# A change to a kernel

A Trainium2 kernel in raw Bass. Each change is traced through the code before it is run; then its result is given, and at the end why.

## The inputs

The reference program's inputs, by name, type and shape:

~~~text
x: float32 [16, 256, 256]
ctx_1024: float32 [16, 256, 256]
mask_BxS2_bk1: bool [16, 256]
L0_attn_A: float32 [64, 64]
L0_attn_Bm: float32 [256, 64]
L0_attn_W_imp: float32 [256, 64]
L0_attn_W_router: float32 [64, 256]
L0_attn_compress: float32 [64, 256, 128]
L0_attn_K: float32 [8192, 128]
L0_attn_V: float32 [8192, 256]
L0_xattn_Wq: float32 [256, 1024]
L0_xattn_Wkv: float32 [256, 2048]
L0_xattn_Wo: float32 [1024, 256]
L0_xattn_bo: float32 [256]
L0_ffn_controller: float32 [256, 32, 4]
L0_ffn_f1: float32 [256, 32, 4, 32]
L0_ffn_bias: float32 [32, 4, 32]
L0_ffn_f2: float32 [32, 4, 32, 256]
~~~

## The kernel

This version passes the check below. Parts that the changes do not touch are left out, as marked.

~~~python
from contextlib import ExitStack
import numpy as np
import concourse.bass as bass
from concourse import mybir
F32 = mybir.dt.float32
F32R = mybir.dt.float32r
U32 = mybir.dt.uint32
U8 = mybir.dt.uint8
ALU = mybir.AluOpType
ACT = mybir.ActivationFunctionType
AX = mybir.AxisListType.X
P = 128
B, S, D = 16, 256, 256
KT = D // P
TT = S // P
SD = 64
NC = 64
# ... lines 18 to 24 left out
GT = 32
SLOTS = 128
F = 32
NG = B * S // GT
NT = B * S // P
NQ = SLOTS // 4
# ... lines 31 to 38 left out
CB = 512
CH = 2048
NCH = NK // CH
PER = CH // CB
# ... lines 43 to 50 stand in the diff
    cross, mid, prep, out = (0 <= c + n < B for n in (0, 1, 3, -1))
    jobs = []
    if cross:
        jobs += [("K", c, j) for j in range(4)]
    if out:
        jobs += [("WO", c - 1, t) for t in range(TT)]
    if cross:
# ... lines 58 to 60 left out
    if cross:
        jobs += [("PV", c, j) for j in range(NP // 2)]
# ... lines 63 to 68 stand in the diff
    rsc = nc.dram_tensor("den_scratch", [4, 2, 4, S], F32, kind="Internal").ap()
    scd = nc.dram_tensor("shared_compress", [B * KT, P * R], F32, kind="Internal").ap()
    x2d = nc.dram_tensor("x2_scratch", [B * S, D], F32, kind="Internal").ap()
    with ExitStack() as ctx:
        names = {}
        def sem(name):
            if name not in names:
                names[name] = ctx.enter_context(nc.semaphore(name))
            return names[name]
        def sb(stack, name, shape, dt=F32):
            return stack.enter_context(nc.sbuf_tensor(name, shape, dt))
# ... lines 80 to 91 stand in the diff
        neghalf = sb(ctx, "neghalf", [P, 2])
        main = ctx.enter_context(ExitStack())
        kh, kl = sb(main, "keysT_hi", [P, NK], F32R), sb(main, "keysT_lo", [P, NK], F32R)
        wh, wl = sb(main, "wqkv_hi", [P, 3, KT, INNER], F32R), sb(main, "wqkv_lo", [P, 3, KT, INNER], F32R)
        wo = sb(main, "wo", [P, NP, D])
        bob = sb(main, "bo_bcast", [P, D])
# ... lines 98 to 149 left out
        ag2 = sb(work, "ln2_aggr", [P, TT, 2])
        ve2 = sb(work, "ln2_var", [P, TT])
        rs2 = sb(work, "ln2_rstd", [P, TT])
        x1 = [sb(work, f"x1_{i}", [P, TT, D]) for i in range(2)]
# ... lines 154 to 158 left out
        vv = sb(work, "v", [P, KT, INNER])
        ex = [sb(work, f"exp{i}", [P, KT, S]) for i in range(NEX)]
# ... lines 161 to 196 stand in the diff
        def need(eng, name, v):
            if v > 0:
                eng.wait_ge(sem(name), v)
        def job_bank(key):
            return pp[JOB[key] % 2]
        def job_free(eng, key):
            need(eng, f"proj_free{JOB[key] % 2}", JOB[key] // 2)
        def job_full(eng, key):
            need(eng, f"proj_full{JOB[key] % 2}", JOB[key] // 2 + 1)
        def job_done(eng, key):
            need(eng, f"proj_free{JOB[key] % 2}", JOB[key] // 2 + 1)
# ... lines 208 to 210 left out
            return sem(f"proj_free{JOB[key] % 2}")
        def score_block(c, e):
# ... lines 213 to 218 stand in the diff
            need(eng, ("ffn2_act", "ffn2_dve")[u % 2], u // 2 + 1)
        sc_bank = [sp_[0], sp_[1], scp[0][:, 0:512], scp[0][:, 512:1024]]
# ... lines 221 to 224 left out
        def _(sp):
            for dst, src in ((pw[:, 1, :], A), (tpw[0][:, :], AT), (bmt[:, :], BmT), (wit[:, :], WimpT),
                             (pw[:, 0, :], ident[0:SD, 0:SD]), (qw[:, 0, :], ident[0:SD, 0:SD]), (idn[:, :], ident)):
                sp.dma_start(dst, src).then_inc(sem("small_in"), 16)
            for q in range(4):
                n = B * S // 4
                sp.dma_start(xTa[:, :, q * n:(q + 1) * n], xT[:, :, q * n:(q + 1) * n]).then_inc(sem("xTa_in"), 16)
            sp.dma_start(wrt[:, :, :], WrT).then_inc(sem("xTa_in"), 16)
            for n in range(5):
                sp.dma_start(cst[n][:, :], comp[:, n * 512:(n + 1) * 512]).then_inc(sem(f"comp_in{n}"), 16)
            for n in range(NCS):
                m = n + 4
                if 5 <= m < NCS:
                    sp.wait_ge(sem("comp_used"), m - 4)
                    sp.dma_start(cst[m % 5][:, :], comp[:, m * 512:(m + 1) * 512]).then_inc(sem(f"comp_in{m % 5}"), 16)
                sp.wait_ge(sem("sc_evac"), n + 1)
                sp.dma_start(scd[:, n * 512:(n + 1) * 512], scs[n % 4]).then_inc(sem(f"sc_store{n % 4}"), 16)
            for n in range(4):
                sp.wait_ge(sem(f"sc_store{n}"), 16 * NCS // 4)
            sp.wait_ge(sem("stage_split"), len(STAGES))
            sp.wait_ge(sem("stage_hi"), len(STAGES))
            sp.wait_ge(sem("main_ready"), 1)
            for c in TURNS:
                m, a, p = c + 1, c + 2, c - 1
# ... lines 249 to 255 stand in the diff
                    if a + 1 >= 0:
                        job_full(sp, ("q", a + 1, 0))
                    sp.dma_start(xt[:, :, :], xT[:, :, (a + 2) * S:(a + 3) * S]).then_inc(sem("xt_in"), 16)
                    sp.dma_start(sct[:, :, :], scd_v[a + 2]).then_inc(sem("sct_in"), 16)
# ... lines 260 to 265 stand in the diff
                        need(sp, "rden_done", n + 1)
                        sp.dma_start(rsc_v[n % 4], rden[0:P:16, :]).then_inc(sem("rden_stored"), 16)
                        sp.wait_ge(sem("rden_stored"), 16 * (n + 1))
                        need(sp, "sim_full", NP * c + 4 * h + 4)
                        for o in range(2):
                            sp.dma_start(kt[64 * o:64 * o + 64, 4 * h:4 * h + 4, :],
                                         rsc[n % 4, o].unsqueeze(0).to_broadcast([64, 4, S])).then_inc(sem(f"rb_in{h}"), 16)
# ... lines 273 to 298 stand in the diff
                return nc.tensor.matmul(o, l, r, start=start, stop=stop, skip_group_check=True)
            def mm3(o, lh, ll, rh, rl, first, last):
                mm(o, lh, rh, start=first, stop=False)
                mm(o, lh, rl, start=False, stop=False)
                return mm(o, ll, rh, start=False, stop=last)
            pe.wait_ge(sem("small_in"), 16 * 7)
            for r in range(8):
                if r:
                    pe.wait_ge(sem("pow_evac"), r)
                src, n = (pw, 1 << r) if r < 4 else (qw, 1 << (r - 4))
                m = 7 if r == 7 else n
                mm(scp[r % 2][0:SD, 0:m * SD], tpw[r][:, :], src[:, 1:1 + m, :].rearrange("p a b -> p (a b)"))
                last = mm(scp[r % 2][0:SD, 512:512 + SD], src[:, n, :], tpw[r][:, :])
# ... lines 312 to 361 left out
            mm(pp[1][0:NC, 0:B], ones[:, :], nw[:, 0, :]).then_inc(sem("pre_pe"), 1)
# ... lines 363 to 374 left out
            def score(c, e):
                n, batch, tile, r = score_block(c, e)
# ... lines 377 to 383 left out
                mm3(scb[n % 3], hi, lo, kh[:, kc], kl[:, kc], True, True).then_inc(sem("score_full"), 1)
# ... lines 385 to 409 left out
            def values(c, j):
# ... lines 411 to 424 left out
                if j % 2 == 0:
                    need(pe, "rden_done", 2 * c + j // 2)
                for k in range(KT):
                    for q in range(4):
                        last = mm(den[32 * q:32 * q + 32, :], sel[:, j % 2, :], ex[(H * c + 4 * j + q) % NEX][:, k, :],
                                  start=(j % 2 == 0 and k == 0), stop=(j % 2 == 1 and k == KT - 1))
                last.then_inc(sem("den_full"), 1)
            def shared_q(batch):
                key = ("q", batch, 0)
                need(pe, "xt_in", 16 * (batch + 1))
                need(pe, "sct_in", 16 * (batch + 1))
                job_free(pe, key)
# ... lines 437 to 442 stand in the diff
                if cross:
                    need(pe, "ctx_lo", c + 1)
                for j in range(4):
                    if cross:
                        project(("K", c, j), 1, 2 * j * P, cth, ctl)
                    score(c, j)
                for tile in range(TT):
                    if out:
                        key = ("WO", p, tile)
# ... lines 452 to 459 left out
                if cross:
                    need(pe, "x1_lo", TT * (c + 1))
                for j in range(4):
                    if cross and j == 3:
                        sims(c, 0)
                    if cross:
                        project(("Q", c, j), 0, 2 * j * P, x1h, x1l)
                    score(c, 8 + j)
                if prep:
                    shared_q(a + 1)
# ... lines 470 to 478 stand in the diff
                    values(c, NP // 2 - 1)
                if mid:
                    need(pe, "ctx_lo", m + 1)
                for j in range(4):
                    if mid:
                        key, tile, hf = ("V", m, j), j // 2, j % 2
                        job_free(pe, key)
                        for k in range(KT):
                            tc, cs = slice(tile * P, (tile + 1) * P), slice(hf * 512, (hf + 1) * 512)
                            last = mm3(job_bank(key)[:, :], cth[:, k, tc], ctl[:, k, tc], wh[:, 2, k, cs],
                                       wl[:, 2, k, cs], k == 0, k == KT - 1)
                        last.then_inc(full(key), 1)
                    score(c, 28 + j)
# ... lines 492 to 532 stand in the diff
                if q >= 2:
                    hidden_done(pe, q - 2)
                for k in range(KT):
                    for s in range(4):
                        r = slice(F * s, F * (s + 1))
                        last = mm(pp[q % 2][r, 0:NG], f1q[j % NF][:, k, i * P + F * s:i * P + F * (s + 1)], dtt[:, k, :, 4 * q + s, :], k == 0, k == KT - 1)
                last.then_inc(sem("ffn1_pe"), 1)
            def expert_out(j):
# ... lines 541 to 546 left out
                for i in range(2):
                    for k in range(KT):
                        for s in range(4):
                            r = slice(F * s, F * (s + 1))
                            c0 = s % 2 * CB + (2 * i + k) * NG
                            last = mm(set2[(2 * j + s // 2) % 3][:, c0:c0 + NG], f2q[j % NF][r, i, k * P:(k + 1) * P],
                                      hb[(2 * j + i) % 4][r, :])
                last.then_inc(sem("ffn2_pe"), 1)
            def inter_transpose(n):
                need(pe, "inter_evac", n - 2)
# ... lines 557 to 563 stand in the diff
                need(pe, "sum3", n - 1)
                for g in range(4):
# ... lines 566 to 583 stand in the diff
                    expert_in(2 * j + 3)
                if j >= 0:
# ... lines 586 to 588 left out
            for n in range(-2, NT):
                if n + 2 < NT:
# ... lines 591 to 594 left out
        def _(act):
            for n, (src, c, hi, lo) in enumerate(STAGES):
# ... lines 597 to 599 left out
                act.dma_start(stg[n % 2][:, :], src[:, c * STW:(c + 1) * STW]).then_inc(sem(f"stage_in{n % 2}"), 16)
                if n >= 1:
                    m = n - 1
                    act.wait_ge(sem(f"stage_in{m % 2}"), 16 * (m // 2 + 1))
                    nc.scalar.copy(STAGES[m][2], stg[m % 2][:, :]).then_inc(sem("stage_hi"), 1)
            m = len(STAGES) - 1
            act.wait_ge(sem(f"stage_in{m % 2}"), 16 * (m // 2 + 1))
            nc.scalar.copy(STAGES[m][2], stg[m % 2][:, :]).then_inc(sem("stage_hi"), 1)
            for dst, src in ((wo[:, :, :], Wo), (bob[:, :], bo), (cix[:, :, :], cidx), (mcu[:, :, :], mcol)):
                act.dma_start(dst, src).then_inc(sem("main_const"), 16)
# ... lines 610 to 616 left out
            for n in range(NCS):
# ... lines 618 to 620 left out
                nc.scalar.copy(scs[n % 4], sc_bank[n % 4][0:B * KT, :]).then_inc(sem("sc_evac"), 1)
# ... lines 622 to 629 left out
            def score_out(c, e):
                n, batch, tile, r = score_block(c, e)
# ... lines 632 to 637 left out
                nc.scalar.copy(srow[n // PER % 2][:, i * CB:(i + 1) * CB], scb[n % 3]).then_inc(sem("score_evac"), 1)
            def x1_hi(batch, tile):
                need(act, "x1T_pe", TT * batch + tile + 1)
                nc.scalar.copy(x1h[:, :, tile * P:(tile + 1) * P],
                               sp_[tile][:, 0:D].rearrange("p (k s) -> p k s", k=KT)).then_inc(sem("x1_hi"), 1)
            def exps(c, p):
                need(act, "sim_full", NP * c + p + 1)
                for o in range(2):
                    i = H * c + 2 * p + o
                    need(act, "den_full", (i - NEX) // 4 + 1)
                    nc.scalar.activation(ex[i % NEX][:, :, :].rearrange("p k s -> p (k s)"), sp_[o][:, :],
                                         ACT.Exp, scale=A_SCALE).then_inc(sem("exp_done"), 1)
# ... lines 650 to 655 stand in the diff
                for j in range(4):
                    if cross:
# ... lines 658 to 662 left out
                for j in range(4):
                    if cross and j == 3:
                        exps(c, 0)
                    if cross:
# ... lines 667 to 670 left out
                if prep:
                    key = ("q", a + 1, 0)
                    job_full(act, key)
                    nc.scalar.copy(qth[(a + 1) % 2][:, :], job_bank(key)[:, 0:S]).then_inc(sem("q_hi"), 1)
# ... lines 675 to 683 stand in the diff
                        need(act, "ct_in", 16 * (m + 1))
                        nc.scalar.copy(cth[:, :, :], ct[:, :, :]).then_inc(sem("ctx_hi"), 1)
                if cross:
# ... lines 687 to 691 left out
                    if 0 <= a < B and j == 1:
                        weights8(a, 0)
# ... lines 694 to 715 stand in the diff
                nc.scalar.activation(hb[q % 4][:, :], pp[q % 2][:, 0:NG], ACT.Relu, bias=fbt[:, q:q + 1])\
# ... lines 717 to 723 stand in the diff
                last.then_inc(sem("ffn2_act"), 1)
            def inter_out(n):
                need(act, "inter_pe", n + 1)
                need(act, "comb_pe", n - NI + 1)
                for i in range(2):
# ... lines 729 to 742 stand in the diff
                    hidden(2 * j + 2)
                if j >= 0:
                    expert_evac(2 * j)
            for n in range(NT):
                inter_out(n)
        @block.vector
        def _(dve):
            def after(name, ins, n):
                ins.then_inc(sem(name), 1)
                dve.wait_ge(sem(name), n)
# ... lines 753 to 767 left out
            for n in range(4):
                dve.wait_ge(sem("ba_pe"), n + 1)
                nc.vector.tensor_copy(ba[:, n // 2, 8 * (n % 2):8 * (n % 2) + 8, :].rearrange("p a b -> p (a b)"),
                                      sp_[n % 2][:, :]).then_inc(sem("ba_evac"), 1)
# ... lines 772 to 774 left out
            for n in range(4):
                dve.wait_ge(sem("router_pe"), n + 1)
                src = sp_[n % 2][:, :].rearrange("p (g n) -> p g n", n=NC)
                after("router_max", nc.vector.tensor_reduce(rmx[:, 8 * n:8 * n + 8], src, AX, ALU.max), n + 1)
                nc.vector.tensor_tensor(rte[:, 8 * n:8 * n + 8, :], src,
                                        rmx[:, 8 * n:8 * n + 8].unsqueeze(2).to_broadcast([P, 8, NC]),
                                        ALU.subtract).then_inc(sem("router_sub"), 1)
# ... lines 782 to 784 left out
            nc.vector.tensor_copy(ht[:, :], pp[1][0:SD, 0:B]).then_inc(sem("pre_dve"), 1)
# ... lines 786 to 808 left out
            nc.vector.tensor_copy(nw[:, 0, :], pp[0][0:NC, 0:B]).then_inc(sem("pre_dve"), 1)
# ... lines 810 to 825 left out
            def own(ins):
                n_own[0] += 1
                ins.then_inc(sem("own"), 1)
                dve.wait_ge(sem("own"), n_own[0])
            def candidates(c, s):
                g = NCH * TT * c + 3 * NCH + AHEAD // PER + s
                batch, tile, i = g // (NCH * TT), g // NCH % TT, g % NCH
# ... lines 833 to 838 left out
            def merge(batch, tile):
# ... lines 840 to 848 left out
                with nc.allow_low_precision(reason="one index below 2^24 and zeros: exact"):
                    nc.vector.tensor_reduce(i8[:, tile, :], eq[:, :, :], AX, ALU.add).then_inc(sem("idx_done"), 1)
            def value_sum(batch, tile, ks):
                if ks[0] == 0:
                    need(dve, "w8_exp", TT * batch + tile + 1)
                    own(nc.vector.reciprocal(wsum[:, tile, 1:2], wsum[:, tile, 0:1]))
                    own(nc.vector.tensor_scalar(w8[:, tile, :], w8[:, tile, :], wsum[:, tile, 1:2], None, ALU.mult))
                    need(dve, f"xn_in{tile}", 16 * (batch + 1))
                    need(dve, "vg_in", 16 * TOPK * (TT * batch + tile + 1))
                for k in ks:
                    own(nc.vector.scalar_tensor_tensor(acc[:, tile, :], vg[:, k, :], w8[:, tile, k:k + 1],
                                                       acc[:, tile, :], ALU.mult, ALU.add))
                if ks[-1] == TOPK - 1:
                    own(nc.vector.bn_stats(st[:, tile, :], acc[:, tile, :]))
                    own(nc.vector.bn_aggr(ag[:, tile, :], st[:, tile, :]))
                    nc.vector.tensor_scalar(ve[:, tile:tile + 1], ag[:, tile, 1:2], EPS, None, ALU.add)\
# ... lines 865 to 871 stand in the diff
                need(dve, "x1_hi", TT * batch + tile + 1)
                ts = slice(tile * P, (tile + 1) * P)
                nc.vector.tensor_tensor(x1l[:, :, ts], sp_[tile][:, 0:D].rearrange("p (k s) -> p k s", k=KT),
                                        x1h[:, :, ts].bitcast(F32), ALU.subtract).then_inc(sem("x1_lo"), 1)
            def den_inverse(c, h):
# ... lines 877 to 879 left out
                nc.vector.reciprocal(rden[:, :], den).then_inc(sem("rden_done"), 1)
            def residual2(batch, tile, z):
                key = ("WO", batch, tile)
# ... lines 883 to 888 stand in the diff
                if mid:
# ... lines 890 to 900 left out
                if out:
                    for tile in range(TT):
                        job_done(dve, ("WO", p, tile))
                        own(nc.vector.bn_stats(st2[:, tile, :], z[:, tile, :]))
                        own(nc.vector.bn_aggr(ag2[:, tile, :], st2[:, tile, :]))
                    nc.vector.tensor_scalar(ve2[:, :], ag2[:, :, 1], EPS, None, ALU.add).then_inc(sem("sum2_done"), 1)
                candidates(c, 2)
                if prep:
                    key = ("q", a + 1, 0)
                    need(dve, "q_hi", a + 2)
                    nc.vector.tensor_tensor(qtl[(a + 1) % 2][:, :], job_bank(key)[:, 0:S],
                                            qth[(a + 1) % 2][:, :].bitcast(F32), ALU.subtract).then_inc(free(key), 1)
# ... lines 913 to 926 stand in the diff
                    merge(a, 0)
# ... lines 928 to 955 stand in the diff
                nc.vector.tensor_scalar(hb[q % 4][:, :], pp[q % 2][:, 0:NG], fbt[:, q:q + 1], 0.0, ALU.add, ALU.max)\
# ... lines 957 to 963 stand in the diff
                last.then_inc(sem("ffn2_dve"), 1)
# ... lines 965 to 990 stand in the diff
                    hidden(2 * j + 3)
                if j >= 0:
                    expert_evac(2 * j + 1)
            for n in range(NT + 2):
                if n < NT:
# ... lines 996 to 999 left out
        def _(pool):
            for n, (src, c, hi, lo) in enumerate(STAGES):
# ... lines 1002 to 1017 left out
            for c in TURNS:
                m, a, p = c + 1, c + 2, c - 1
                cross, mid, attn, out = (0 <= b < B for b in (c, m, a, p))
# ... lines 1021 to 1052 left out
                for half in range(2):
                    if cross:
                        need(pool, f"rb_in{half}", 32 * (c + 1))
                        job_done(pool, ("PV", c, 2 * half))
                        job_done(pool, ("PV", c, 2 * half + 1))
                        hs = slice(4 * half, 4 * half + 4)
                        nc.gpsimd.tensor_tensor(qt[:, hs, :], qt[:, hs, :], kt[:, hs, :], ALU.mult)\
# ... lines 1060 to 1066 stand in the diff
                pool.dma_start(f2q[j % NF][:, :, :], f2_t[j]).then_inc(sem(f"fq_in{j % NF}"), 16)
            for n in range(NT):
                u = n % U
                need(pool, "aggr3", n + 1)
                need(pool, "out_done", n - U + 1)
                nc.gpsimd.tensor_scalar(ve3[u][:, :], ag3[u][:, 1:2], EPS, None, ALU.add).then_inc(sem("var3"), 1)
                need(pool, "var3", n + 1)
                nc.gpsimd.tensor_tensor(rs3[u][:, :], ve3[u][:, :], neghalf[:, 0:1], ALU.pow).then_inc(sem("rstd3"), 1)
# ... lines 1075 to 1106 left out
        "ctrl": tiled(a["L0_ffn_controller"].reshape(D, SLOTS)),
# ... lines 1108 to 1124 left out
~~~

## The check

Each version is built for the chip and then run in the instruction-level simulator with its race detector on. The run must end, and the outputs must be finite and agree with the reference within bounds. A version can fail by a data race, a semaphore race, a deadlock, NaN or inf, wrong values, a read of memory that it has not written, or a refusal by the build. The simulator fills memory that was never written with NaN and refuses most reads of bytes that still belong to an earlier tile.

## Change 1, to the kernel above

~~~diff
--- before.py
+++ after.py
@@ -43,8 +43,7 @@
 SCORES = NK // CB
 NEX = 6
 U = 4
-NX = 6
-NF = 9
+NF = 4
 NI = 3
 AHEAD = 12
 def turn_jobs(c):
@@ -63,6 +62,8 @@
     if mid:
         jobs += [("V", c + 1, j) for j in range(4)]
     return jobs
+NS = 13
+SEL = 8
 JOB = {key: n for n, key in enumerate(key for c in range(-3, B + 1) for key in turn_jobs(c))}
 def build(nc, x, xT, ctxT, mcol, A, AT, BmT, WimpT, WrT, comp, KmT, V, Wq, Wk, Wv, Wo, bo, ctrl, f1, fb, f2,
           ident, tie, cidx, out):
@@ -80,12 +81,14 @@
         def ps(name, cols):
             return ctx.enter_context(nc.psum_tensor(name, [P, cols], F32))
         big = ps("score_bank", 4 * CB)
-        simb = ps("sim_bank", 2 * CB)
+        side = ps("side_bank", 4 * CB)
+        simb = side[:, 0:2 * CB]
         scp = [big[:, 0:2 * CB], big[:, 2 * CB:4 * CB]]
         sp_ = [simb[:, 0:CB], simb[:, CB:2 * CB]]
         bank4 = big[:, :].rearrange("p (g c) -> p g c", g=4)
-        set2 = [big[:, 0:2 * CB], big[:, 2 * CB:4 * CB], simb[:, :]]
-        pp = [ps(f"proj_bank{i}", 512) for i in range(2)]
+        set2 = [big[:, 0:2 * CB], big[:, 2 * CB:4 * CB], simb]
+        set4 = [bank4, side[:, :].rearrange("p (g c) -> p g c", g=4)]
+        pp = [side[:, (2 + i) * CB:(3 + i) * CB] for i in range(2)]
         scb = [scp[0][:, 0:CB], scp[0][:, CB:2 * CB], scp[1][:, 0:CB]]
         den = scp[1][:, CB:CB + S]
         idn = sb(ctx, "identity", [P, P])
@@ -161,36 +164,34 @@
         rden = sb(work, "den_recip", [P, S])
         main.close()
         exl = ctx.enter_context(ExitStack())
-        dtt = sb(exl, "dispatchedT", [P, KT, NG // 2, SLOTS, 2])
+        xall = sb(exl, "x2_all", [P, B, 2, D])
         pma = sb(exl, "permT_all", [P, B * S])
         ctr = sb(exl, "controller", [P, KT, SLOTS])
         tiet = sb(exl, "tie", [P, GT])
         fbt = sb(exl, "ffn_bias", [P, NQ])
-        xb = [sb(exl, f"x2_pair{u}", [P, 2, D]) for u in range(NX)]
         xbt = [sb(exl, f"x2T_pair{u}", [P, KT, 2, P]) for u in range(2)]
         lg = sb(exl, "logits", [P, 8, GT])
         mx = sb(exl, "logit_max", [P, 8])
-        pt = [sb(exl, f"perm_pair{u}", [P, 2, SLOTS]) for u in range(2)]
+        pt = [sb(exl, f"perm{u}", [P, SLOTS]) for u in range(4)]
         hb = [sb(exl, f"hidden{u}", [P, NG]) for u in range(4)]
+        dtt = sb(exl, "dispatchedT", [P, KT, NT, SLOTS, 4])
         d2 = exl.enter_context(ExitStack())
         f1q = [sb(d2, f"f1_quads{u}", [P, KT, 2 * P]) for u in range(NF)]
         f2q = [sb(d2, f"f2_quads{u}", [P, 2, D]) for u in range(NF)]
         d2.close()
         d3 = exl.enter_context(ExitStack())
         it_ = [sb(d3, f"inter{u}", [P, 4, D]) for u in range(NI)]
-        zz = [sb(d3, f"x3_sum{u}", [P, D]) for u in range(U)]
         st3 = [sb(d3, f"stats3_{u}", [P, 6]) for u in range(U)]
         ag3 = [sb(d3, f"aggr3_{u}", [P, 2]) for u in range(U)]
         ve3 = [sb(d3, f"var3_{u}", [P, 1]) for u in range(U)]
         rs3 = [sb(d3, f"rstd3_{u}", [P, 1]) for u in range(U)]
-        oo = [sb(d3, f"out_tile{u}", [P, D]) for u in range(U)]
         d3.close()
         V_rows = V
         scd_v = scd.rearrange("(b k) (p r) -> b p k r", k=KT, r=R)
         xn_v = x.rearrange("(b t p) d -> b t p d", p=P, t=TT)
         rsc_v = rsc.rearrange("n o (j e) s -> n e o j s", j=2, e=2)
         x2_v = x2d.rearrange("(b t p) d -> b p t d", p=P, t=TT)
-        x2_t = x2d.rearrange("(j t p) d -> j p t d", p=P, t=2)
+        x2_g = x2d.rearrange("(j t p) d -> p j t d", p=P, t=2)
         f2_t = f2.rearrange("(j i) p d -> j p i d", i=2)
         out_t = out.rearrange("(n p) d -> n p d", p=P)
         block = ctx.enter_context(nc.Block())
@@ -213,6 +214,14 @@
             n = 2 * SCORES * c + 3 * SCORES + AHEAD + e
             return n, n // (2 * SCORES), n // SCORES % TT, n % SCORES
         TURNS = range(-4, B + 1)
+        def select_step(c, i):
+            n = SEL * (c - (B - 2)) + i
+            return (n if 0 <= n < B - 1 else None), (n - 1 if 0 <= n - 1 < B - 1 else None)
+        def x2_there(eng, j):
+            if j < NS:
+                need(eng, f"x2_in{j // 4}", 16)
+            else:
+                need(eng, "x2_done", j + 1)
         def hidden_done(eng, q):
             need(eng, ("hidden_act", "hidden_dve")[q % 2], q // 2 + 1)
         def unit_done(eng, u):
@@ -249,7 +258,7 @@
                 if 0 <= m < B:
                     need(sp, "ctx_lo", m)
                     sp.dma_start(ct[:, :, :], ctxT[:, :, m * S:(m + 1) * S]).then_inc(sem("ct_in"), 16)
-                if 0 <= p < B:
+                if 0 <= p < NS:
                     need(sp, "x2_done", p + 1)
                     sp.dma_start(x2_v[p], x1[p % 2][:, :, :]).then_inc(sem("x2_stored"), 16)
                 if 0 <= a + 2 < B:
@@ -260,6 +269,15 @@
                 if 0 <= a < B:
                     need(sp, "x1_done", TT * (a - 1) + 1)
                     sp.dma_start(acc[:, 0, :], xn_v[a, 0]).then_inc(sem("xn_in0"), 16)
+                if c == B - 2:
+                    sp.wait_ge(sem("score_full"), B * TT * SCORES)
+                    sp.wait_ge(sem("x2_stored"), 16 * NS)
+                    sp.dma_start(ctr[:, :, :], ctrl).then_inc(sem("ctr_in"), 16)
+                    for j in range(0, NS, 4):
+                        e = min(j + 4, NS)
+                        sp.dma_start(xall[:, j:e], x2_g[:, j:e]).then_inc(sem(f"x2_in{j // 4}"), 16)
+                    sp.dma_start(tiet[:, :], tie).then_inc(sem("tie_in"), 16)
+                    sp.dma_start(fbt[:, :], fb).then_inc(sem("fb_in"), 16)
                 for h in range(2):
                     n = 2 * c + h
                     if 0 <= c < B:
@@ -273,26 +291,11 @@
                     if h == 0 and 0 <= a < B:
                         need(sp, "x1_done", TT * a)
                         sp.dma_start(acc[:, 1, :], xn_v[a, 1]).then_inc(sem("xn_in1"), 16)
-            sp.wait_ge(sem("x2_stored"), 16 * B)
-            def pair_load(n):
-                sp.dma_start(xb[n % NX][:, :, :], x2_t[n % B]).then_inc(sem(f"xb_in{n % NX}"), 16)
-            pair_load(0)
-            sp.dma_start(ctr[:, :, :], ctrl).then_inc(sem("ctr_in"), 16)
-            sp.dma_start(tiet[:, :], tie).then_inc(sem("tie_in"), 16)
-            for n in range(1, NX):
-                pair_load(n)
-            sp.dma_start(fbt[:, :], fb).then_inc(sem("fb_in"), 16)
-            for n in range(NX, B + NX):
-                need(sp, "disp_pe", n - NX + 1)
-                pair_load(n)
             for n in range(NT):
                 need(sp, "out_done", n + 1)
-                sp.dma_start(out_t[n], oo[n % U][:, :]).then_inc(sem(f"out_stored{n % U}"), 16)
-                if n % 2 == 1 and n // 2 + NX < B:
-                    need(sp, "sum3", n + 1)
-                    pair_load(B + n // 2 + NX)
-            for u in range(U):
-                sp.wait_ge(sem(f"out_stored{u}"), 16 * NT // U)
+                sp.dma_start(out_t[n], xall[:, n // 2, n % 2, :]).then_inc(sem(f"out_stored{n % 4}"), 16)
+            for u in range(4):
+                sp.wait_ge(sem(f"out_stored{u}"), 16 * NT // 4)
         @block.tensor
         def _(pe):
             def mm(o, l, r, start=True, stop=True):
@@ -437,6 +440,28 @@
                 for k in range(KT):
                     last = mm(job_bank(key)[:, 0:S], sct[:, k, :], xt[:, k, :], k == 0, k == KT - 1)
                 last.then_inc(full(key), 1)
+            def x2_transpose(j):
+                x2_there(pe, j)
+                need(pe, "score_evac", B * TT * SCORES)
+                need(pe, "x2T_evac", j)
+                for t in range(2):
+                    for k in range(KT):
+                        last = nc.tensor.transpose(scb[0][:, (2 * k + t) * P:(2 * k + t + 1) * P],
+                                                   xall[:, j, t, k * P:(k + 1) * P], idn[:, :])
+                last.then_inc(sem("x2T_pe"), 1)
+            def logit(j, bank):
+                need(pe, "ctr_in", 16)
+                need(pe, "x2T_evac", j + 1)
+                need(pe, "logits", j - 1)
+                for k in range(KT):
+                    last = mm(bank, ctr[:, k, :], xbt[j % 2][:, k, :, :].rearrange("p t s -> p (t s)"), k == 0, k == KT - 1)
+                last.then_inc(sem("logit_pe"), 1)
+            def select(c, i):
+                j, k = select_step(c, i)
+                if k is not None:
+                    logit(k, scb[1 + k % 2][:, 0:2 * P])
+                if j is not None:
+                    x2_transpose(j)
             for c in TURNS:
                 m, a, p = c + 1, c + 2, c - 1
                 cross, mid, prep, out = (0 <= b < B for b in (c, m, a + 1, p))
@@ -470,9 +495,12 @@
                 for j in range(NP // 2):
                     if cross and j:
                         sims(c, 2 * j)
+                    select(c, 2 * j)
+                    if cross and j:
                         values(c, j - 1)
                     if cross:
                         sims(c, 2 * j + 1)
+                    select(c, 2 * j + 1)
                     for e in range(4):
                         score(c, 12 + 4 * j + e)
                 if cross:
@@ -492,41 +520,16 @@
                 if mid:
                     x1_transpose(m, 0)
                     x1_transpose(m, 1)
-            def x2_transpose(j):
-                need(pe, "x2T_evac", j - 1)
-                need(pe, f"xb_in{j % NX}", 16 * (j // NX + 1))
-                for t in range(2):
-                    for k in range(KT):
-                        last = nc.tensor.transpose(sp_[j % 2][:, (2 * k + t) * P:(2 * k + t + 1) * P],
-                                                   xb[j % NX][:, t, k * P:(k + 1) * P], idn[:, :])
-                last.then_inc(sem("x2T_pe"), 1)
-            def logit(j):
-                need(pe, "ctr_in", 16)
-                need(pe, "x2T_evac", j + 1)
-                need(pe, "logits", j)
+            def perm_transpose(n):
+                need(pe, "perm_done", n // 2 + 1)
+                return nc.tensor.transpose(set4[n % 2][:, 0, D:D + P], pma[:, n * P:(n + 1) * P], idn[:, :])
+            def dispatch(n):
                 for k in range(KT):
-                    last = mm(pp[0][:, 0:2 * P], ctr[:, k, :], xbt[j % 2][:, k, :, :].rearrange("p t s -> p (t s)"),
-                              k == 0, k == KT - 1)
-                last.then_inc(sem("logit_pe"), 1)
-            def perm_transpose(j):
-                need(pe, "perm_done", j + 1)
-                need(pe, "perm_evac", j)
-                for t in range(2):
-                    last = nc.tensor.transpose(pp[1][:, t * P:(t + 1) * P], pma[:, (2 * j + t) * P:(2 * j + t + 1) * P],
-                                               idn[:, :])
-                last.then_inc(sem("perm_pe"), 1)
-            def dispatch(j):
-                need(pe, "perm_evac", j + 1)
-                need(pe, "disp_act", j)
-                need(pe, "disp_dve", j)
-                for t in range(2):
-                    for k in range(KT):
-                        c0 = (2 * t + k) * P
-                        for g in range(4):
-                            r = slice(GT * g, GT * (g + 1))
-                            last = mm(bank4[:, g, c0:c0 + SLOTS], xb[j % NX][r, t, k * P:(k + 1) * P],
-                                      pt[j % 2][r, t, :])
-                last.then_inc(sem("disp_pe"), 1)
+                    for g in range(4):
+                        r = slice(GT * g, GT * (g + 1))
+                        last = mm(set4[n % 2][:, g, k * P:(k + 1) * P], xall[r, n // 2, n % 2, k * P:(k + 1) * P],
+                                  pt[n % 4][r, :])
+                return last
             def expert_in(q):
                 j, i = q // 2, q % 2
                 need(pe, f"fq_in{j % NF}", 32 * (j // NF + 1))
@@ -557,7 +560,7 @@
                 for g in range(4):
                     for k in range(KT):
                         c0 = g * D + k * P
-                        last = nc.tensor.transpose(set2[n % 3][:, c0:c0 + P], dtt[:, k, 2 * n + g // 2, :, g % 2], idn[:, :])
+                        last = nc.tensor.transpose(set2[n % 3][:, c0:c0 + P], dtt[:, k, n, :, g], idn[:, :])
                 last.then_inc(sem("inter_pe"), 1)
             def collect(n):
                 need(pe, "inter_evac", n + 1)
@@ -566,18 +569,31 @@
                     t0 = n * P + GT * g
                     last = mm(pp[n % 2][GT * g:GT * (g + 1), 0:D], pma[:, t0:t0 + GT], it_[n % NI][:, g, :])
                 last.then_inc(sem("comb_pe"), 1)
-            pe.wait_ge(sem("x2_stored"), 16 * B)
-            for j in range(-2, B + 1):
-                if j >= 1:
-                    dispatch(j - 1)
-                if j + 2 < B:
-                    x2_transpose(j + 2)
-                if 0 <= j + 1 < B:
-                    logit(j + 1)
-                if 0 <= j < B:
-                    perm_transpose(j)
-            pe.wait_ge(sem("disp_act"), B)
-            pe.wait_ge(sem("disp_dve"), B)
+            for t in range(TT):
+                job_done(pe, ("WO", B - 1, t))
+            need(pe, "rden_done", 2 * B)
+            need(pe, "logits", B - 1)
+            for n in range(-2, NT):
+                if n >= 0:
+                    need(pe, ("disp_act", "disp_dve")[n % 2], n // 2 + 1)
+                    x2_there(pe, n // 2)
+                    last = dispatch(n)
+                if n + 2 < NT:
+                    last = perm_transpose(n + 2)
+                if n == 4:
+                    need(pe, "x2_done", B)
+                    for t in range(2):
+                        for k in range(KT):
+                            last = nc.tensor.transpose(set4[0][:, 1 + 2 * t, D + k * P:D + (k + 1) * P],
+                                                       xall[:, B - 1, t, k * P:(k + 1) * P], idn[:, :])
+                if n == 7:
+                    need(pe, "x2T_evac", B)
+                    for k in range(KT):
+                        last = mm(set4[1][:, 3, D:2 * D], ctr[:, k, :],
+                                  xbt[(B - 1) % 2][:, k, :, :].rearrange("p t s -> p (t s)"), k == 0, k == KT - 1)
+                last.then_inc(sem(f"disp_pe{n % 2}"), 1)
+            pe.wait_ge(sem("disp_act"), NT // 2 + 1)
+            pe.wait_ge(sem("disp_dve"), NT // 2 + 1)
             for j in range(-1, NQ // 2):
                 if 2 * j + 3 < NQ:
                     expert_in(2 * j + 2)
@@ -650,6 +666,13 @@
             def heads_out(key, to):
                 job_full(act, key)
                 nc.scalar.copy(to, job_bank(key)[:, :]).then_inc(free(key), 1)
+            def select(c, i):
+                j = select_step(c, i)[0]
+                if j is not None:
+                    need(act, "x2T_pe", j + 1)
+                    need(act, "logit_pe", j - 1)
+                    nc.scalar.copy(xbt[j % 2][:, :, :, :].rearrange("p k t s -> p (k t s)"), scb[0])\
+                        .then_inc(sem("x2T_evac"), 1)
             for c in TURNS:
                 m, a = c + 1, c + 2
                 cross, mid, prep = (0 <= b < B for b in (c, m, a + 1))
@@ -675,9 +698,12 @@
                 for j in range(NP // 2):
                     if cross and j:
                         exps(c, 2 * j)
+                    select(c, 2 * j)
+                    if cross and j:
                         heads_out(("PV", c, j - 1), qt[:, 2 * j - 2:2 * j, :].rearrange("p a s -> p (a s)"))
                     if cross:
                         exps(c, 2 * j + 1)
+                    select(c, 2 * j + 1)
                     for e in range(4):
                         score_out(c, 12 + 4 * j + e)
                     if mid and j == 0:
@@ -694,22 +720,6 @@
                 if mid:
                     x1_hi(m, 0)
                     x1_hi(m, 1)
-            def x2T_out(j):
-                need(act, "x2T_pe", j + 1)
-                need(act, "logit_pe", j - 1)
-                nc.scalar.copy(xbt[j % 2][:, :, :, :].rearrange("p k t s -> p (k t s)"), sp_[j % 2])\
-                    .then_inc(sem("x2T_evac"), 1)
-            def perm_out(j):
-                need(act, "perm_pe", j + 1)
-                need(act, "disp_pe", j - 1)
-                nc.scalar.copy(pt[j % 2][:, :, :].rearrange("p t s -> p (t s)"), pp[1][:, 0:2 * P])\
-                    .then_inc(sem("perm_evac"), 1)
-            def disp_out(j):
-                need(act, "disp_pe", j + 1)
-                for t in range(2):
-                    last = nc.scalar.copy(dtt[:, :, 4 * j + 2 * t + 0, :, :],
-                                          bank4[:, 0:2, t * D:(t + 1) * D].rearrange("p g (k s) -> p k s g", k=KT))
-                last.then_inc(sem("disp_act"), 1)
             def hidden(q):
                 need(act, "ffn1_pe", q + 1)
                 need(act, "ffn2_pe", q // 2 - 1)
@@ -717,7 +727,7 @@
                     .then_inc(sem("hidden_act"), 1)
             def expert_evac(u):
                 need(act, "ffn2_pe", u // 2 + 1)
-                src = set2[u % 3].rearrange("p (s i k n g) -> p i k n s g", s=2, i=2, k=KT, g=2)
+                src = set2[u % 3].rearrange("p (s i k n g) -> p i k n s g", s=2, i=2, k=KT, g=4)
                 for i in range(2):
                     s0 = 4 * u + 4 * i
                     last = nc.scalar.copy(dtt[:, :, :, s0:s0 + 2, :], src[:, i])
@@ -729,14 +739,18 @@
                     last = nc.scalar.copy(it_[n % NI][:, 2 * i:2 * i + 2, :].rearrange("p g d -> p (g d)"),
                                           set2[n % 3][:, i * CB:(i + 1) * CB])
                 last.then_inc(sem("inter_evac"), 1)
-            act.wait_ge(sem("x2_stored"), 16 * B)
-            for j in range(-2, B + 1):
-                if j >= 1:
-                    disp_out(j - 1)
-                if j + 2 < B:
-                    x2T_out(j + 2)
-                if 0 <= j < B:
-                    perm_out(j)
+            for n in range(-2, NT, 2):
+                need(act, "disp_pe0", n // 2 + 2)
+                if n >= 0:
+                    last = nc.scalar.copy(dtt[:, :, n, :, :], set4[0][:, :, 0:D].rearrange("p g (k s) -> p k s g", k=KT))
+                if n + 2 < NT:
+                    last = nc.scalar.copy(pt[(n + 2) % 4][:, :], set4[0][:, 0, D:D + P])
+                last.then_inc(sem("disp_act"), 1)
+                if n == 4:
+                    need(act, "logit_pe", B - 2)
+                    nc.scalar.copy(xbt[(B - 1) % 2][:, :, :, :],
+                                   set4[0][:, 1:4:2, D:2 * D].rearrange("p t (k s) -> p k t s", k=KT))\
+                        .then_inc(sem("x2T_evac"), 1)
             act.wait_ge(sem("fb_in"), 16)
             for j in range(-1, NQ // 2):
                 if 2 * j + 3 < NQ:
@@ -865,7 +879,7 @@
                         .then_inc(sem("sum_done"), 1)
             def value_norm(batch, tile):
                 need(dve, "rstd1", TT * batch + tile + 1)
-                need(dve, "x2_stored", 16 * (batch - 1))
+                need(dve, "x2_stored", 16 * min(batch - 1, NS))
                 nc.vector.tensor_scalar(x1[batch % 2][:, tile, :], acc[:, tile, :], ag[:, tile, 0:1],
                                         rs[:, tile:tile + 1], ALU.subtract, ALU.mult).then_inc(sem("x1_done"), 1)
             def x1_lo(batch, tile):
@@ -883,6 +897,22 @@
                 job_full(dve, key)
                 nc.vector.tensor_tensor(z[:, tile, :], job_bank(key)[:, 0:D], z[:, tile, :], ALU.add)\
                     .then_inc(free(key), 1)
+            def perm(j, bank):
+                if j == 0:
+                    need(dve, "tie_in", 16)
+                need(dve, "logit_pe", j + 1)
+                src = bank.rearrange("p (g t) -> p g t", t=GT)
+                after("logits", nc.vector.tensor_tensor(lg[:, :, :], src,
+                                                        tiet[:, :].unsqueeze(1).to_broadcast([P, 8, GT]), ALU.add), j + 1)
+                own(nc.vector.tensor_reduce(mx[:, :], lg[:, :, :], AX, ALU.max))
+                after("perm_done", nc.vector.tensor_tensor(
+                    pma[:, 2 * j * P:2 * (j + 1) * P].rearrange("p (g t) -> p g t", t=GT), lg[:, :, :],
+                    mx[:, :].unsqueeze(2).to_broadcast([P, 8, GT]), ALU.is_equal), j + 1)
+            def select(c, places):
+                for i in places:
+                    j = select_step(c, i)[1]
+                    if j is not None:
+                        perm(j, scb[1 + j % 2][:, 0:2 * P])
             for c in TURNS:
                 m, a, p = c + 1, c + 2, c - 1
                 cross, mid, attn, prep, out = (0 <= b < B for b in (c, m, a, a + 1, p))
@@ -913,14 +943,17 @@
                 if out:
                     need(dve, "rstd2", p + 1)
                     for tile in range(TT):
-                        last = nc.vector.tensor_scalar(z[:, tile, :], z[:, tile, :], ag2[:, tile, 0:1],
+                        to = z[:, tile, :] if p < NS else xall[:, p, tile, :]
+                        last = nc.vector.tensor_scalar(to, z[:, tile, :], ag2[:, tile, 0:1],
                                                        rs2[:, tile:tile + 1], ALU.subtract, ALU.mult)
                     last.then_inc(sem("x2_done"), 1)
                 candidates(c, 3)
+                select(c, (0, 1))
                 if mid:
                     value_norm(m, 0)
                     value_sum(m, 1, range(TOPK))
                 candidates(c, 4)
+                select(c, (2, 3))
                 if cross:
                     den_inverse(c, 0)
                 if attn:
@@ -928,28 +961,15 @@
                 if mid:
                     value_norm(m, 1)
                 candidates(c, 5)
+                select(c, (4, 5))
                 if cross:
                     den_inverse(c, 1)
+                select(c, (6, 7))
                 candidates(c, 6)
                 candidates(c, 7)
                 if mid:
                     x1_lo(m, 0)
                     x1_lo(m, 1)
-            def perm(j):
-                need(dve, "logit_pe", j + 1)
-                src = pp[0][:, 0:2 * P].rearrange("p (g t) -> p g t", t=GT)
-                after("logits", nc.vector.tensor_tensor(lg[:, :, :], src,
-                                                        tiet[:, :].unsqueeze(1).to_broadcast([P, 8, GT]), ALU.add), j + 1)
-                own(nc.vector.tensor_reduce(mx[:, :], lg[:, :, :], AX, ALU.max))
-                after("perm_done", nc.vector.tensor_tensor(
-                    pma[:, 2 * j * P:2 * (j + 1) * P].rearrange("p (g t) -> p g t", t=GT), lg[:, :, :],
-                    mx[:, :].unsqueeze(2).to_broadcast([P, 8, GT]), ALU.is_equal), j + 1)
-            def disp_out(j):
-                need(dve, "disp_pe", j + 1)
-                for t in range(2):
-                    last = nc.vector.tensor_copy(dtt[:, :, 4 * j + 2 * t + 1, :, :],
-                                                 bank4[:, 2:4, t * D:(t + 1) * D].rearrange("p g (k s) -> p k s g", k=KT))
-                last.then_inc(sem("disp_dve"), 1)
             def hidden(q):
                 need(dve, "ffn1_pe", q + 1)
                 need(dve, "ffn2_pe", q // 2 - 1)
@@ -957,7 +977,7 @@
                     .then_inc(sem("hidden_dve"), 1)
             def expert_evac(u):
                 need(dve, "ffn2_pe", u // 2 + 1)
-                src = set2[u % 3].rearrange("p (s i k n g) -> p i k n s g", s=2, i=2, k=KT, g=2)
+                src = set2[u % 3].rearrange("p (s i k n g) -> p i k n s g", s=2, i=2, k=KT, g=4)
                 for i in range(2):
                     s0 = 4 * u - 2 + 4 * i
                     last = nc.vector.tensor_copy(dtt[:, :, :, s0:s0 + 2, :], src[:, i])
@@ -965,26 +985,29 @@
             def residual(n):
                 u = n % U
                 need(dve, "comb_pe", n + 1)
-                x = B + n // 2
-                need(dve, f"xb_in{x % NX}", 16 * (x // NX + 1))
-                after("sum3", nc.vector.tensor_tensor(zz[u][:, :], pp[n % 2][:, 0:D], xb[x % NX][:, n % 2, :], ALU.add), n + 1)
-                own(nc.vector.bn_stats(st3[u][:, :], zz[u][:, :]))
+                z = xall[:, n // 2, n % 2, :]
+                after("sum3", nc.vector.tensor_tensor(z, pp[n % 2][:, 0:D], z, ALU.add), n + 1)
+                own(nc.vector.bn_stats(st3[u][:, :], z))
                 need(dve, "rstd3", n - U + 1)
                 nc.vector.bn_aggr(ag3[u][:, :], st3[u][:, :]).then_inc(sem("aggr3"), 1)
             def norm3(n):
                 u = n % U
                 need(dve, "aggr3", n + 1)
                 need(dve, "rstd3", n + 1)
-                need(dve, f"out_stored{u}", 16 * (n // U))
-                nc.vector.tensor_scalar(oo[u][:, :], zz[u][:, :], ag3[u][:, 0:1], rs3[u][:, :], ALU.subtract,
+                z = xall[:, n // 2, n % 2, :]
+                nc.vector.tensor_scalar(z, z, ag3[u][:, 0:1], rs3[u][:, :], ALU.subtract,
                                         ALU.mult).then_inc(sem("out_done"), 1)
-            dve.wait_ge(sem("x2_stored"), 16 * B)
-            dve.wait_ge(sem("tie_in"), 16)
-            for j in range(-1, B + 1):
-                if j >= 1:
-                    disp_out(j - 1)
-                if j + 1 < B:
-                    perm(j + 1)
+            for n in range(-1, NT, 2):
+                need(dve, "disp_pe1", n // 2 + 2)
+                if n >= 0:
+                    last = nc.vector.tensor_copy(dtt[:, :, n, :, :], set4[1][:, :, 0:D].rearrange("p g (k s) -> p k s g", k=KT))
+                if n + 2 < NT:
+                    last = nc.vector.tensor_copy(pt[(n + 2) % 4][:, :], set4[1][:, 0, D:D + P])
+                if n != 7:
+                    last.then_inc(sem("disp_dve"), 1)
+                else:
+                    perm(B - 1, set4[1][:, 3, D:2 * D])
+                    nc.vector.tensor_copy(mx[:, :], mx[:, :]).then_inc(sem("disp_dve"), 1)
             dve.wait_ge(sem("fb_in"), 16)
             for j in range(-1, NQ // 2):
                 if 2 * j + 3 < NQ:
@@ -1060,7 +1083,7 @@
                             .then_inc(sem("ot_done"), 1)
                     if attn and half == 0:
                         gather(a, 0, range(5, TOPK))
-            pool.wait_ge(sem("x2_stored"), 16 * B)
+            job_full(pool, ("WO", B - 1, TT - 1))
             for j in range(NQ // 2):
                 need(pool, "ffn2_pe", j - NF + 1)
                 pool.dma_start(f1q[j % NF][:, :, :], f1[:, :, 2 * j * P:2 * (j + 1) * P]).then_inc(sem(f"fq_in{j % NF}"), 16)
~~~

### Trace

1. Hunks in order.
- Constants: `NX` removed, `NF` 9 to 4, `NS = 13`, `SEL = 8`.
- PSUM: `simb` and `pp` become slices of `side`; `set4 = [bank4, side]`.
- SBUF: `xall` replaces `xb`, `zz`, `oo`; `dtt` is reshaped and moved after `hb`; four `pt`.
- `select_step`, `x2_there` added.
- SP: x2 is stored only for p < 13; at c = 14 it loads `ctr`, `xall`, `tiet`, `fbt`; the output leaves from `xall`.
- PE, ACT, DVE: transposes, logits and `perm` move into the turns, on `scb`; the dispatch loop becomes per tile on `disp_pe0/1`.
- DVE: x2 for p ≥ 13 goes to `xall`; `residual`, `norm3` work in place.
- Pool: the weight loads start on `job_full(WO, 15, 1)`.

2. Space. PSUM is 4 + 4 banks. SBUF in `exl`: `xall` 32768 B, `pma` 16384, `ctr` 1024, `tiet` 128, `fbt` 128, `xbt` 4096, `lg` 1024, `mx` 32, `pt` 2048, `hb` 2048, `dtt` 131072, `f1q`/`f2q` 16384: 207136 B, plus `idn` 512 and `neghalf` 8. About 208 KiB is usable with the default DMA scratch, so at least some 5 KiB remains. One line of allocation may be left out, but the printed total fits.

3. Aliasing. `exl` is allocated after `main.close()`, so it overlays `main`. `kh`, `kl` come first there. Everything from `xall` to `hb` is 59680 B. `NK` is left out. With `AHEAD = 12`, `3 * NCH` and `TOPK` it is at least a multiple of 2048; at 8192 `kh`+`kl` span 65536 B and cover these tiles. Is `kh` dead at c = 14? `score_block`: n = 2S·c + 3S + 12 + e; batch 15 ends at n = 32S − 1. With 32 scores per turn (S = 16): 32c + 60 + e ≤ 511 gives c = 14, e ≤ 3. `sp.wait_ge(sem("score_full"), B * TT * SCORES)` precedes the loads, so all `kh`/`kl` reads are complete.

4. Direct writes to `xall`. p = 13 is written by DVE at c = 14, after `need(dve, "rstd2", 14)`. Does this follow the last score? The residual needs the WO job of p = 13, which PE issues after `score(14, 0..3)`. Matmuls complete in program order (the Trainium skill, "TensorE: Matmul & The Clock Gate"). `job_full(dve, key)` carries that order to DVE.

5. Shared semaphores. `x2_stored` is waited at 16·13 on SP after all 13 stores. At c = 14, p = 13 is not stored, and p = 12 was stored at c = 13. `value_norm` waits 16·min(batch − 1, 13): batch 14 gives 13 and batch 15 gives 13. Each store waits `x2_done` p + 1, and intermediate waits exist already. Batch 15 overwrites `x1[1]`, last read by DVE's own norm of p = 13 at c = 14. `value_norm(15, 0)` runs in the same turn after it, on the same engine; its `tensor_scalar` is a write after that read. The last norm increments `x2_done`, which DVE never waits on directly. In between come `candidates(14, 3)` and `select(14, (0, 1))` with `perm(0)`: `need(dve, "logit_pe", 1)`. That follows `x2T_evac` 1 and batch 0 only, not `x2_done` 14. But `after("logits", …)` and `own` wait for later DVE instructions of an in-order queue, which bounds the earlier reads. The rstd1 wait adds nothing further. This stays a small risk. `x2_in0..3` each carry one DMA: ranges 0:4, 4:8, 8:12, 12:13.

6. Select schedule. c = 14: n = 0..7, so j = 0..7, k = 0..6. c = 15: n = 8..15, so j = 8..14, k = 7..14. c = 16: n = 16 gives j None and k = 15, which fails `< 15`. Batch 15 is left to the dispatch loop. j = 13 needs `x2_done` 14 (c = 14); j = 14 at c = 15, i = 6 needs 15, which DVE gives early in c = 15.

7. Banks. `scb[0..2]` are banks 0 to 2; `den` is bank 3. `x2_transpose(0)` waits for all `score_evac`. `logit(k)` waits `x2T_evac` k + 1 and `logits` k − 1, the reader of the same bank two steps back. The transpose waits `x2T_evac` j. ACT waits `logit_pe` j − 1 before it reuses `xbt`. `lg` reuse is closed by `after("perm_done")`.

8. Deadlock in the turns? SP at c = 14 blocks on `score_full` 512 before its h loop; that needs only the first PE block of c = 14, whose rb loads came at c = 13. DVE order: perm 0 (needs PE place 1), perms 1 and 2, then `den_inverse(c, 0)`. PE order: select(2), values(0), sims(3), select(3), sims(4), select(4), values(1). Does values(0) or (1) need `rden_done` of this turn? `need(pe, "rden_done", 2 * c + j // 2)` at j = 0 is 28, from the previous turn. Perm 2 needs place 3, before values(1), which completes den. `den_inverse(c, 0)` follows. values(2) needs 2c + 1, after select(6); logit(5) at place 6 needs `logits` 4, that is perm 3, which DVE runs after `den_inverse(c, 0)`, needing only values(1). logit(6) needs perm 4. `den_inverse(c, 1)` needs values(3), after place 7. No cycle. DVE's `value_norm(m, 1)` depends on pool lines that are left out.

9. Dispatch entry. PE waits both WO jobs freed, `rden_done` 32, `logits` 15. n = −2 writes bank 0, last read by ACT for j = 14; logit(14) waited `x2T_evac` 15. n = −1 writes `side` bank 0 (`sp_[0]`), whose exps precede the PV and WO jobs.

10. Counts. `disp_pe0` takes n = −2..30, 17 increments; ACT waits n//2 + 2 = 1..17. DVE at n = −1: −1 + 2 = 1; n = 31: 17. dispatch(n) waits n//2 + 1, the evacuation of n − 2, which also wrote `pt[n % 4]`. The final waits are 17. `pt[(n+2) % 4]` was last read by dispatch(n − 2), earlier on PE.

11. n = 4. PE puts batch 15 transposes into banks 1 and 3, columns 256:512. ACT increments `disp_act` to 4 on the `pt` copy, and only then issues the `xbt` copy from `set4[0][:, 1:4:2, D:2 * D]`. PE at n = 5 works on `side`, waiting only `disp_dve` 3. At n = 6 it waits `disp_act` ≥ 6//2 + 1 = 4, already met, and dispatch(6) writes `set4[0][:, g, 0:256]` for g = 1 and 3. Is it ordered after the `xbt` copy? `need(pe, "x2T_evac", B)` comes only at n = 7. Nothing orders TensorE's writes of banks 1 and 3 against ScalarE's read. The columns are disjoint, but the Trainium skill, "PSUM — Partial Sum Buffer", states that two engines on one bank and quadrant collide even at different addresses. The n = 7 case avoids this by moving the `disp_dve` increment behind `perm`; the n = 4 case does not.

12. n = 7. The logit goes to `side` bank 3; DVE runs perm(15) and then increments. The `mx` self-copy follows `after("perm_done")`. `perm_transpose(30)` needs `perm_done` 16, met.

13. Remaining. `f1q` overlays late `main`/`work` bytes; `job_full(WO, 15, 1)` replaces a later wait, while DVE still uses `x1`, `st2`, `ag2`. At offset about 190 KiB the overlaid tiles cannot be fixed, as allocation lines are left out. The `dtt` index n, g = 4 matches token groups. Output stores are waited only at their total.

14. Weighing. The unordered pair of step 11 is missing a wait on every schedule and is the first firm fault. It is a bank conflict on disjoint bytes, so it shows only if banks are tracked; the overlay in step 13 is a second possible race. The forecast is a data race.

Verdict before the run: it fails with a data race (chance of passing: 36 in 100).

### Result

The version failed with a data race.

~~~text
PsumBankConflict: PSUM bank conflict (core 0): PE WRITE(score_bank) and the earlier Activation READ(score_bank) both use PSUM bank 1, partitions 0-31, and nothing orders them: the earlier instruction is Activation instruction #1212 and engine PE is only synchronized with Activation instructions through #1211.
Prior Instruction I-12245 : ACT TensorCopy wait:S[logit_pe]>=14 out=[dt.float32@x2T_pair1_set:[[512, 128], [1, 512]]] in=[dt.float32@score_bank_set+768:[[2048, 128], [128, 2], [1024, 2], [1, 128]]]  update:S[x2T_evac]++1
Current Instruction I-8040 :  PE Matmult out=[dt.float32@score_bank_set+512:[[2048, 128], [1, 128]]] in=[dt.float32@perm2_set+4096:[[128, 32], [1, 128]], dt.float32@x2_all_set+263680:[[8192, 32], [1, 128]]] start_tensor_calc=True stop_tensor_calc=True tile_size=(32, 128) tile_position=(32, 0) 
~~~

## Trying a fix

Step 11 found it: x2 offset 263680 is partition 32, element 1536, hence `dispatch(6)`; ACT #1212 is the `xbt` copy. `x2T_evac` 16 must precede that dispatch. Separately, `perm(15)` awaits `logit_pe` 16, but `logit` gives only 15; `disp_pe1` 5 already covers the n = 7 matmul.

~~~diff
--- before.py
+++ after.py
@@ -577,4 +577,6 @@
                 if n >= 0:
                     need(pe, ("disp_act", "disp_dve")[n % 2], n // 2 + 1)
+                    if n == 6:
+                        need(pe, "x2T_evac", B)
                     x2_there(pe, n // 2)
                     last = dispatch(n)
@@ -588,5 +590,4 @@
                                                        xall[:, B - 1, t, k * P:(k + 1) * P], idn[:, :])
                 if n == 7:
-                    need(pe, "x2T_evac", B)
                     for k in range(KT):
                         last = mm(set4[1][:, 3, D:2 * D], ctr[:, k, :],
@@ -901,5 +902,5 @@
                 if j == 0:
                     need(dve, "tie_in", 16)
-                need(dve, "logit_pe", j + 1)
+                need(dve, "logit_pe", min(j + 1, B - 1))
                 src = bank.rearrange("p (g t) -> p g t", t=GT)
                 after("logits", nc.vector.tensor_tensor(lg[:, :, :], src,
~~~

ACT reaches the `xbt` copy after `disp_pe0` 4 and needs only `logit_pe` 14, so PE's earlier wait closes no cycle and orders banks 1 and 3; it still precedes the logit of n = 7. Capping DVE's wait at 15 removes a deadlock behind the first fault, while `disp_pe1` 5 orders the read. The remaining risk is a fault after dispatch, in the expert overlay or the in-place output. A pass is likely. Chance of passing: 84 in 100.

The patched version passed the check.

The patched version passed, so banks 1 and 3 are now ordered and DVE gets past `perm(15)`; it was not run on a chip. It cures both faults, though no run tested the `logit_pe` cap alone. It gives up the overlap of `dispatch(6)` with the `xbt` copy, also in banks 0 and 2. Raising `disp_act` from that copy would also order the pair (not run).

## Why change 1 failed

The rule comes from the Trainium skill, "PSUM — Partial Sum Buffer": two engines must not access one bank and quadrant at once, even at disjoint columns. The kernel before the change copied `xbt` out of `sp_`, while `dispatch` wrote `bank4`, so the two met in no bank.

The second fault has its own rule: a wait must not ask for more increments than the code gives, even when another semaphore already signals the event.

A chip would be harmed when the copy and the dispatch access bank 1 or 3 at the same time (not run): the page gives a collision error and mostly wrong data for the reader.

The trace in hindsight. Step 11 decided it, with the right pair and cause.

Step 12 is false in its "`perm_done` 16, met". `perm(B - 1, …)` waits for `logit_pe` ≥ 16, but `logit` runs for k = 0..14 and the n = 7 matmul raises only `disp_pe1`. DVE would stall, `disp_dve` would stop at 4, and PE would hang at n = 9 (not run). The patched version lowers that wait to 15 and keeps the `disp_dve` increment behind `perm`, which step 12 describes.

Step 11's "waiting only `disp_dve` 3" omits `x2_in0` and `perm_done` 4; neither orders the pair.

The message settles step 14's doubt: banks are tracked. Steps 3, 8 and 13 rested on a guessed `NK` or left-out lines. The patched version keeps step 13's pool wait, and the checker accepts it.

To carry over. When an extra read of a PSUM bank is added to an evacuation step, check that the semaphore which frees the bank for TensorE is raised by the last read of that bank or by something ordered after it, or that TensorE waits for that read in another way, even when the columns are disjoint. When a helper is called from a new place, check that each count it waits for is still reached there.
